# A change to a kernel

A Trainium2 kernel in Tile for eight cores. Each change is traced through the code before it is run; then its result is given, and at the end why.

## The inputs

From the reference program:

~~~python
kernel_name = 'mk_adj_preln_d1_adj_r2_a637f5'
_drawn_inputs = setup_float32
def setup_float32(seed: int=0):
    np.random.seed(seed)
    _w = jnp.asarray
    def _rec_inputs():
        import jax
        import jax.numpy as jnp
        _gk = jax.random.key(0)
        x = -0.0005207 + 1.001 * jax.random.normal(jax.random.fold_in(_gk, 1), (4096, 256), jnp.float32)
        _a = jax.random.bernoulli(jax.random.fold_in(_gk, 2), 0.00390625, (4096, 4096))
        _af = _a.astype(jnp.float32)
        adj = _af
        return (x, adj)
    x, adj = _rec_inputs()
    def _L0_gnn_setup():
        import jax, jax.numpy as jnp
        import numpy as np
        N = 2048
        INPUT_DIM = 256
        KEY_DIM = 64
        OUT_DIM = 256
        N_HEADS = 8
        IDENTITY_BIAS = 0.01
        MASK_VAL = 1e+16
        def _xavier(key, shape, gain=np.sqrt(2.0)):
            std = gain * np.sqrt(2.0 / (shape[-2] + shape[-1]))
            return jax.random.normal(key, shape, dtype=jnp.float32) * np.float32(std)
        key = jax.random.key(0)
        kx, ka, kk, kq, kv, ko = jax.random.split(key, 6)
        node_matrix = jax.random.normal(kx, (N, INPUT_DIM), dtype=jnp.float32)
        adjacency_matrix = jax.random.bernoulli(ka, 0.01, (N, N)).astype(jnp.float32)
        Wks = _xavier(kk, (N_HEADS, INPUT_DIM, KEY_DIM))
        Wqs = _xavier(kq, (N_HEADS, INPUT_DIM, KEY_DIM))
        Wvs = _xavier(kv, (N_HEADS, INPUT_DIM, KEY_DIM))
        Wo = _xavier(ko, (N_HEADS, KEY_DIM, OUT_DIM))
        return {'node_matrix': node_matrix, 'adjacency_matrix': adjacency_matrix, 'Wks': Wks, 'Wqs': Wqs, 'Wvs': Wvs, 'Wo': Wo}
    _L0_gnn_all = _L0_gnn_setup()
    _L0_gnn_in = {k: v for k, v in _L0_gnn_all.items() if k in ('Wks', 'Wqs', 'Wvs', 'Wo')}
    del _L0_gnn_all
    return {'x': x, 'adj': adj, 'L0_gnn_Wks': _L0_gnn_in['Wks'], 'L0_gnn_Wqs': _L0_gnn_in['Wqs'], 'L0_gnn_Wvs': _L0_gnn_in['Wvs'], 'L0_gnn_Wo': _L0_gnn_in['Wo']}
def setup_float32(seed=0):
    import zlib
    import numpy as np
    out = dict(_drawn_inputs(seed))
    spreads = {}
    factors = {}
    for name, (base, spread) in spreads.items():
        noise = np.random.default_rng([zlib.crc32(name.encode()), seed]).standard_normal(out[name].shape)
        drawn = base * np.exp(spread * noise) if base else spread * noise
        out[name] = jnp.asarray(drawn.astype(out[name].dtype))
    for name, factor in factors.items():
        out[name] = (out[name] * factor).astype(out[name].dtype)
    return out
def setup_inputs():
    return {k: jnp.asarray(v).astype(jnp.bfloat16) for k, v in setup_float32(0).items()}
~~~

## The kernel

This version passes the check below.

~~~python
from contextlib import ExitStack
import concourse.bass as bass
import concourse.tile as tile
from concourse import mybir
from concourse.masks import make_identity
BF = mybir.dt.bfloat16
F32 = mybir.dt.float32
ACTF = mybir.ActivationFunctionType
ALU = mybir.AluOpType
AX = mybir.AxisListType
H, D, KD, NQ, NK = 8, 256, 64, 512, 4096
NS = 8
VW = 129
EXP001 = 1.0100501670841680
PBUFS = 9
def input_shard_spec():
    rows = (("core_a", "core_b", "hbm"), None)
    return {"x": rows, "adj": rows}
def kernel(tc, ins, outs):
    with ExitStack() as ctx:
        body(tc, ins, outs, ctx)
def body(tc, ins, outs, ctx):
    nc = tc.nc
    x, adj = ins["x"], ins["adj"]
    wk, wq, wv, wo = (ins["L0_gnn_" + n] for n in ("Wks", "Wqs", "Wvs", "Wo"))
    out = outs[0]
    groups = [list(range(8))]
    const = ctx.enter_context(tc.tile_pool(name="const", bufs=1))
    work = ctx.enter_context(tc.tile_pool(name="work", bufs=2))
    stage = ctx.enter_context(tc.tile_pool(name="stage", bufs=6))
    ppool = ctx.enter_context(tc.tile_pool(name="p", bufs=PBUFS))
    spsum = ctx.enter_context(tc.tile_pool(name="s", bufs=2, space=bass.MemoryType.PSUM))
    opsum = ctx.enter_context(tc.tile_pool(name="o", bufs=2, space=bass.MemoryType.PSUM))
    ctx.enter_context(tc.manual_schedule())
    def after(a, b, reason):
        tc.add_manual_dep(a.ins, b.ins.name,
                          mybir.DependencyInfo(mybir.DependencyClass.Sync, mybir.DependencyReason.DATA),
                          reason=reason)
    x_sb = const.tile([128, 4, D], BF, name="x_sb")
    nc.sync.dma_start(out=x_sb[:], in_=x[:, :].rearrange("(t p) d -> p t d", p=128))
    wk_sb = const.tile([128, H, 2, KD], BF, name="wk_sb")
    wq_sb = const.tile([128, H, 2, KD], BF, name="wq_sb")
    wv_sb = const.tile([128, H, 2, KD], BF, name="wv_sb")
    for w_sb, w in ((wk_sb, wk), (wv_sb, wv), (wq_sb, wq)):
        nc.sync.dma_start(out=w_sb[:].rearrange("p h c k -> p h (c k)"),
                          in_=w[:, :, :].rearrange("h (p c) k -> p h (c k)", c=2))
    adjn, adj_dma = [], []
    def load_adj(b):
        a = stage.tile([128, 4, NQ], BF, name=f"adjn{b}", tag="stage")
        adj_dma.append(nc.sync.dma_start(
            out=a[:], in_=adj[:, b * NQ:(b + 1) * NQ].rearrange("(t p) c -> p t c", p=128)))
        adjn.append(a)
    load_adj(0)
    load_adj(1)
    epst = const.tile([128, 1], F32, name="epst")
    nc.vector.memset(epst[:], 1e-5)
    warm = const.tile([128, 1], F32, name="warm")
    nc.scalar.activation(out=warm[:], in_=epst[:], func=ACTF.Sqrt)
    ident = const.tile([128, 128], BF, name="ident")
    make_identity(nc, ident[:])
    eye = const.tile([128, 128], BF, name="eye")
    nc.gpsimd.tensor_scalar(out=eye[:], in0=ident[:], scalar1=EXP001, scalar2=0.0, op0=ALU.mult, op1=ALU.add)
    onehot = const.tile([128, 16], F32, name="onehot")
    nc.gpsimd.memset(onehot[:], 0.0)
    nc.gpsimd.memset(onehot[:, 7:8], 1.0)
    mine = const.tile([128, NS], F32, name="mine")
    pid = nc.vector.partition_id()
    nc.vector.tensor_copy(out=mine[:], in_=onehot[:, bass.ds(7 - pid, NS)])
    k_loc = [const.tile([128, 512], BF, name=f"kl{g}") for g in range(4)]
    v_loc = [const.tile([128, 4, VW], BF, name=f"vl{g}") for g in range(4)]
    k_all = [const.tile([128, NS, 512], BF, name=f"ka{g}") for g in range(4)]
    v_all = [const.tile([128, NS, 4 * VW], BF, name=f"va{g}") for g in range(4)]
    for g in range(4):
        nc.gpsimd.memset(v_loc[g][:, :, 64:65], 1.0)
    stats = const.tile([128, 4, 6], F32, name="stats")
    mv = const.tile([128, 4, 2], F32, name="mv")
    rstd = const.tile([128, 4], F32, name="rstd")
    nmr = const.tile([128, 4], F32, name="nmr")
    h_sb = const.tile([128, 4, D], BF, name="h_sb")
    for t in range(4):
        nc.vector.bn_stats(out=stats[:, t], in_=x_sb[:, t])
    for t in range(4):
        nc.vector.bn_aggr(out=mv[:, t], in_=stats[:, t])
    nc.scalar.activation(out=rstd[:], in_=mv[:, :, 1], func=ACTF.Sqrt, bias=epst[:])
    nc.vector.reciprocal(out=rstd[:], in_=rstd[:])
    nc.vector.scalar_tensor_tensor(out=nmr[:], in0=mv[:, :, 0], scalar=-1.0, in1=rstd[:], op0=ALU.mult, op1=ALU.mult)
    hT = const.tile([128, 2, NQ], BF, name="hT")
    tp = spsum.tile([128, 2, NQ], BF, name="tp", tag="s")
    for t in (0, 2, 1, 3):
        if t < 2:
            nc.vector.tensor_scalar(out=h_sb[:, t], in0=x_sb[:, t], scalar1=mv[:, t, 0:1], scalar2=rstd[:, t:t + 1],
                                    op0=ALU.subtract, op1=ALU.mult)
        else:
            nc.scalar.activation(out=h_sb[:, t], in_=x_sb[:, t], func=ACTF.Identity, scale=rstd[:, t:t + 1],
                                 bias=nmr[:, t:t + 1])
        hv = h_sb[:, t].rearrange("p (d c) -> p c d", c=2)
        for c in range(2):
            nc.tensor.transpose(tp[:, c, t * 128:(t + 1) * 128], hv[:, c], ident[:])
    nc.vector.tensor_scalar_max(out=hT[:, 0], in0=tp[:, 0], scalar1=0.0)
    nc.scalar.activation(out=hT[:, 1], in_=tp[:, 1], func=ACTF.Relu)
    nc.scalar.activation(out=warm[:], in_=epst[:], func=ACTF.Exp)
    qT = const.tile([128, H, NQ], BF, name="qT")
    def copy(eng, out, in_):
        return nc.scalar.copy(out=out, in_=in_) if eng is nc.scalar else eng.tensor_copy(out=out, in_=in_)
    def k_pair(g, eng):
        ps = opsum.tile([128, 2, 256], F32, name="kps", tag="o")
        for hh in range(2):
            for c in range(2):
                for par in range(2):
                    rhs = hT[:, c].rearrange("p (j r i) -> p r j i", j=2, r=2)[:, par]
                    nc.tensor.matmul(ps[par * 64:(par + 1) * 64, hh], lhsT=wk_sb[:, 2 * g + hh, c], rhs=rhs,
                                     start=(c == 0), stop=(c == 1))
        return copy(eng, k_loc[g][:], ps[:].rearrange("p h k -> p (h k)"))
    def v_pair(g, eng):
        ps = opsum.tile([128, 4, 2, 64], F32, name="vps", tag="o")
        for l in range(4):
            for c in range(2):
                nc.tensor.matmul(ps[:, l], lhsT=hT[:, c, l * 128:(l + 1) * 128],
                                 rhs=wv_sb[:, 2 * g:2 * g + 2, c], start=(c == 0), stop=(c == 1))
        o = v_loc[g][:]
        copy(eng, o[:, :, 0:64], ps[:, :, 0])
        return copy(eng, o[:, :, 65:129], ps[:, :, 1])
    def q_head(h, eng):
        ps = opsum.tile([128, NQ], F32, name="qps", tag="o")
        for c in range(2):
            for par in range(2):
                nc.tensor.matmul(ps[par * 64:(par + 1) * 64], lhsT=wq_sb[:, h, c], rhs=hT[:, c],
                                 start=(c == 0), stop=(c == 1))
        if eng is nc.scalar:
            nc.scalar.mul(out=qT[:, h], in_=ps[:], mul=KD ** -0.5)
        else:
            nc.vector.tensor_scalar_mul(out=qT[:, h], in0=ps[:], scalar1=KD ** -0.5)
    mT = const.tile([128, 32 * NQ + NQ], BF, name="mT")
    def mask(s):
        ps = spsum.tile([128, 4, NQ], BF, name="mps", tag="s")
        for l in range(4):
            for t in range(4):
                nc.tensor.transpose(ps[:, l, t * 128:(t + 1) * 128],
                                    adjn[s][:, t, l * 128:(l + 1) * 128], ident[:])
        nc.vector.tensor_copy(out=mT[:, s * 2048:(s + 1) * 2048], in_=ps[:].rearrange("p l q -> p (l q)"))
        dg = mT[:, s * 2048:s * 2048 + 2560].rearrange("p (l q) -> p l q", l=4)[:, :, 0:128]
        nc.vector.scalar_tensor_tensor(out=dg, in0=eye[:].unsqueeze(1).broadcast_to([128, 4, 128]),
                                       scalar=mine[:, s:s + 1], in1=dg, op0=ALU.mult, op1=ALU.max)
    def send(dst, src, sem):
        n = cc.remote_dma_broadcast_einops(dst[:], src, remote_sem=cc.sems[sem], repeat="R p f -> S p R f")
        cc.wait_inc(cc.sems[sem], n, acquire=[dst[:]])
        return cc.last_trigger
    def send_k(g):
        return send(k_all[g], k_loc[g][:], g)
    def send_v(g):
        return send(v_all[g], v_loc[g][:].rearrange("p l k -> p (l k)"), 4 + g)
    wo_sb = const.tile([128, 4, D], BF, name="wo_sb")
    cctx = tc.collective(replica_groups=groups, shared_outs=[t[:] for t in k_all + v_all], sems=8)
    cc = cctx.__enter__()
    k_pair(0, nc.vector)
    t0 = send_k(0)
    v_pair(0, nc.scalar)
    send_v(0)
    for b in range(2, 8):
        load_adj(b)
        after(adj_dma[b], t0, "queue behind the first exchange")
    nc.sync.dma_start(out=wo_sb[:], in_=wo[:, :, :].rearrange("(g h) k o -> (h k) g o", h=2))
    q_head(0, nc.vector)
    q_head(1, nc.scalar)
    mask(0)
    k_pair(1, nc.scalar)
    v_pair(1, nc.scalar)
    mask(1)
    k_pair(2, nc.scalar)
    v_pair(2, nc.scalar)
    k_pair(3, nc.scalar)
    v_pair(3, nc.scalar)
    for h in range(2, H):
        q_head(h, nc.scalar if h < 4 else nc.vector)
    units = [(h, 0, 4, [[kt] for kt in range(a, min(a + 3, 32))]) for h in range(H - 1) for a in range(0, 32, 3)]
    banks = [[8 * e + 2 * i + par for i in range(4)] for e in range(4) for par in range(2)]
    units += [(H - 1, t, t + 1, banks[a:a + 3]) for t in range(4) for a in range(0, 8, 3)]
    onat = [const.tile([128, 4, 128], BF, name=f"onat{g}") for g in range(4)]
    on = [const.tile([128, NQ], BF, name=f"on{g}") for g in range(4)]
    acc = const.tile([128, 4, D], F32, name="acc")
    fin = const.tile([128, 4, D], BF, name="fin")
    o_ps, s_of, p_of = {}, {}, {}
    def qk(n):
        h, t0, t1, bk = units[n]
        g, w = h // 2, (t1 - t0) * 128
        ps = spsum.tile([128, 1536], F32, name="sps", tag="s")
        for i in range(len(bk[0])):
            for k, kts in enumerate(bk):
                s, l = divmod(kts[i], 4)
                par, j = l % 2, l // 2
                r = slice(par * 64, par * 64 + 64)
                c0 = (h % 2) * 256 + j * 128
                nc.tensor.matmul(ps[:, k * 512 + i * w:k * 512 + (i + 1) * w], lhsT=k_all[g][r, s, c0:c0 + 128],
                                 rhs=qT[r, h, t0 * 128:t1 * 128], start=True, stop=True)
        s_of[n] = ps
    def ex(n):
        m = len(units[n][3]) * 512
        p = ppool.tile([128, 1536], BF, name="pt", tag="p")
        nc.scalar.activation(out=p[:, :m], in_=s_of.pop(n)[:, :m], func=ACTF.Exp)
        p_of[n] = p
    def mul(n, eng):
        h, t0, t1, bk = units[n]
        p = p_of[n]
        if t1 - t0 == 4:
            a, m = bk[0][0], len(bk) * 512
            eng.tensor_tensor(out=p[:, :m], in0=p[:, :m], in1=mT[:, a * NQ:a * NQ + m], op=ALU.mult)
            return
        mk = mT[:, :32 * NQ].rearrange("p (e i r q) -> p e r i q", e=4, i=4, r=2)
        for k, kts in enumerate(bk):
            pf = p[:, k * 512:k * 512 + 512].rearrange("p (i q) -> p i q", i=4)
            eng.tensor_tensor(out=pf, in0=pf, in1=mk[:, kts[0] // 8, kts[0] % 2, :, t0 * 128:t1 * 128], op=ALU.mult)
    def pv(n):
        h, t0, t1, bk = units[n]
        g, w = h // 2, (t1 - t0) * 128
        first, last = bk[0][0] == 0, bk[-1][-1] == 31
        if first:
            o_ps[h, t0] = opsum.tile([128, NQ], F32, name="ops", tag="o")
        o = o_ps[h, t0]
        p = p_of.pop(n)
        mms = [(k, i, kt, t) for k, kts in enumerate(bk) for i, kt in enumerate(kts) for t in range(t1 - t0)]
        for k, i, kt, t in mms:
            s, l = divmod(kt, 4)
            c0, q0 = l * VW + (h % 2) * 64, k * 512 + i * w + t * 128
            nc.tensor.matmul(o[:, t * 65:t * 65 + 65], lhsT=p[:, q0:q0 + 128], rhs=v_all[g][:, s, c0:c0 + 65],
                             start=first and (k, i, kt, t) == mms[0], stop=last and (k, i, kt, t) == mms[-1])
        if last:
            norm(h, t0, t1)
        return last
    def norm(h, t0, t1):
        n = t1 - t0
        o = o_ps[h, t0][:, :n * 65].rearrange("p (t k) -> p t k", k=65)
        sc, vc = (64, 0) if h % 2 == 0 else (0, 1)
        rc = work.tile([128, 4], F32, name="rc")
        nc.vector.reciprocal(out=rc[:, :n], in_=o[:, :, sc])
        nc.vector.tensor_tensor(out=onat[h // 2][:, t0:t1, (h % 2) * 64:(h % 2) * 64 + 64], in0=o[:, :, vc:vc + 64],
                                in1=rc[:, :n].unsqueeze(2).broadcast_to([128, n, 64]), op=ALU.mult)
    def flip(h, t0, t1):
        g, n = h // 2, t1 - t0
        ps = o_ps[h, t0][:].bitcast(BF)
        for t in range(t0, t1):
            nc.tensor.transpose(ps[:, (t - t0) * 128:(t - t0 + 1) * 128], onat[g][:, t], ident[:])
        nc.vector.tensor_copy(out=on[g][:, t0 * 128:t1 * 128], in_=ps[:, :n * 128])
    def proj(g0, g1, t0, t1, key, base, dst):
        n = t1 - t0
        ps = o_ps[key][:].rearrange("p (t d) -> p t d", d=D)[:, 2 - n:]
        for t in range(t0, t1):
            for g in range(g0, g1):
                nc.tensor.matmul(ps[:, t - t0], lhsT=on[g][:, t * 128:(t + 1) * 128], rhs=wo_sb[:, g],
                                 start=(g == g0), stop=(g == g1 - 1))
        nc.vector.tensor_add(out=dst[:, t0:t1], in0=ps, in1=base[:, t0:t1])
    extra = {}
    def at(i, f, *a):
        extra.setdefault(i, []).append((f, a))
    for s in range(2, 8):
        at((s - 2) * 1 + 1, mask, s)
    for g in range(1, 4):
        at(11 * (g - 1) + 2, send_k, g)
        at(11 * (g - 1) + 2, send_v, g)
    N = len(units)
    im = ip = 0
    for i in range(N + 12):
        if i < N:
            if i == 0:
                qk(0)
            if i + 1 < N:
                qk(i + 1)
            ex(i)
        for f, a in extra.get(i, []):
            f(*a)
        mlag, plag = (2, 6) if i < 11 else (0, 5) if i < 22 else (0, 3)
        while im <= min(i - mlag, N - 1):
            mul(im, nc.gpsimd if im % 7 == 3 and im < N - 6 else nc.vector)
            im += 1
        while ip <= min(i - plag, N - 1):
            h, q0, q1, _ = units[ip]
            if pv(ip):
                if h == 7:
                    at(i + 1, flip, h, q0, q1)
                    at(i + 1, proj, 3, 4, q0, q1, (h, q0), acc, fin)
                elif h % 2 == 1:
                    at(i + 2, flip, h, 0, 4)
                if h == 5:
                    at(i + 4, proj, 0, 3, 0, 2, (5, 0), x_sb, acc)
                    at(i + 6, proj, 0, 3, 2, 4, (5, 0), x_sb, acc)
            ip += 1
    cctx.__exit__(None, None, None)
    every = [stage.tile([128, NS, D], BF, name=f"every{i}", tag="stage") for i in range(4)]
    ov = out[:, :].rearrange("(r t p) d -> p r t d", r=8, p=128)
    with tc.collective(replica_groups=groups, shared_outs=[e[:] for e in every], sems=4) as cc:
        for t in range(4):
            cc.remote_dma_broadcast_einops(every[t][:], fin[:, t], remote_sem=cc.sems[t], repeat="R p f -> S p R f")
        for t in range(4):
            cc.wait_inc(cc.sems[t], 16, acquire=[every[t][:]])
    for t in range(4):
        nc.sync.dma_start(out=ov[:, :, t], in_=every[t][:])
~~~

## The check

Each version is built for the chip and then run in the instruction-level simulator with its race detector on. The run must end, and the outputs must be finite and agree with the reference within bounds. A version can fail by a data race, a semaphore race, a deadlock, NaN or inf, wrong values, a read of memory that it has not written, or a refusal by the build. The simulator fills memory that was never written with NaN and refuses most reads of bytes that still belong to an earlier tile. Tile gives a tile its slot at its first write; tiles of one tag take their slots in the order in which the code first writes them, while other ready work may be reordered; a deadlock over slots is found when the kernel is built.

## Change 1, to the kernel above

~~~diff
--- before.py
+++ after.py
@@ -12,7 +12,7 @@
 NS = 8
 VW = 129
 EXP001 = 1.0100501670841680
-PBUFS = 9
+PBUFS = 8
 def input_shard_spec():
     rows = (("core_a", "core_b", "hbm"), None)
     return {"x": rows, "adj": rows}
@@ -41,34 +41,37 @@
     wk_sb = const.tile([128, H, 2, KD], BF, name="wk_sb")
     wq_sb = const.tile([128, H, 2, KD], BF, name="wq_sb")
     wv_sb = const.tile([128, H, 2, KD], BF, name="wv_sb")
-    for w_sb, w in ((wk_sb, wk), (wv_sb, wv), (wq_sb, wq)):
-        nc.sync.dma_start(out=w_sb[:].rearrange("p h c k -> p h (c k)"),
-                          in_=w[:, :, :].rearrange("h (p c) k -> p h (c k)", c=2))
+    def load_w(h0, h1):
+        for w_sb, w in ((wk_sb, wk), (wv_sb, wv), (wq_sb, wq)):
+            nc.sync.dma_start(out=w_sb[:, h0:h1].rearrange("p h c k -> p h (c k)"),
+                              in_=w[h0:h1].rearrange("h (p c) k -> p h (c k)", c=2))
+    load_w(0, 2)
     adjn, adj_dma = [], []
     def load_adj(b):
-        a = stage.tile([128, 4, NQ], BF, name=f"adjn{b}", tag="stage")
+        a = stage.tile([128, 5, NQ], BF, name=f"adjn{b}", tag="stage")
         adj_dma.append(nc.sync.dma_start(
-            out=a[:], in_=adj[:, b * NQ:(b + 1) * NQ].rearrange("(t p) c -> p t c", p=128)))
+            out=a[:, 0:4], in_=adj[:, b * NQ:(b + 1) * NQ].rearrange("(t p) c -> p t c", p=128)))
         adjn.append(a)
-    load_adj(0)
-    load_adj(1)
+    for b in range(3):
+        load_adj(b)
     epst = const.tile([128, 1], F32, name="epst")
     nc.vector.memset(epst[:], 1e-5)
     warm = const.tile([128, 1], F32, name="warm")
     nc.scalar.activation(out=warm[:], in_=epst[:], func=ACTF.Sqrt)
     ident = const.tile([128, 128], BF, name="ident")
     make_identity(nc, ident[:])
-    eye = const.tile([128, 128], BF, name="eye")
-    nc.gpsimd.tensor_scalar(out=eye[:], in0=ident[:], scalar1=EXP001, scalar2=0.0, op0=ALU.mult, op1=ALU.add)
     onehot = const.tile([128, 16], F32, name="onehot")
     nc.gpsimd.memset(onehot[:], 0.0)
     nc.gpsimd.memset(onehot[:, 7:8], 1.0)
     mine = const.tile([128, NS], F32, name="mine")
-    pid = nc.vector.partition_id()
-    nc.vector.tensor_copy(out=mine[:], in_=onehot[:, bass.ds(7 - pid, NS)])
+    pid = nc.gpsimd.partition_id()
+    nc.gpsimd.tensor_copy(out=mine[:], in_=onehot[:, bass.ds(7 - pid, NS)])
+    mineg = const.tile([128, NS], F32, name="mineg")
+    nc.gpsimd.tensor_scalar(out=mineg[:], in0=mine[:], scalar1=-1.0, scalar2=0.0, op0=ALU.mult, op1=ALU.add)
     k_loc = [const.tile([128, 512], BF, name=f"kl{g}") for g in range(4)]
     v_loc = [const.tile([128, 4, VW], BF, name=f"vl{g}") for g in range(4)]
-    k_all = [const.tile([128, NS, 512], BF, name=f"ka{g}") for g in range(4)]
+    k_all = [const.tile([128, NS, 512], BF, name=f"ka{g}") for g in range(1, 4)]
+    k_head = [const.tile([128, NS, 256], BF, name=f"kh{h}") for h in range(2)]
     v_all = [const.tile([128, NS, 4 * VW], BF, name=f"va{g}") for g in range(4)]
     for g in range(4):
         nc.gpsimd.memset(v_loc[g][:, :, 64:65], 1.0)
@@ -86,8 +89,8 @@
     nc.vector.scalar_tensor_tensor(out=nmr[:], in0=mv[:, :, 0], scalar=-1.0, in1=rstd[:], op0=ALU.mult, op1=ALU.mult)
     hT = const.tile([128, 2, NQ], BF, name="hT")
     tp = spsum.tile([128, 2, NQ], BF, name="tp", tag="s")
-    for t in (0, 2, 1, 3):
-        if t < 2:
+    for t in (0, 3, 1, 2):
+        if t < 3:
             nc.vector.tensor_scalar(out=h_sb[:, t], in0=x_sb[:, t], scalar1=mv[:, t, 0:1], scalar2=rstd[:, t:t + 1],
                                     op0=ALU.subtract, op1=ALU.mult)
         else:
@@ -110,7 +113,11 @@
                     rhs = hT[:, c].rearrange("p (j r i) -> p r j i", j=2, r=2)[:, par]
                     nc.tensor.matmul(ps[par * 64:(par + 1) * 64, hh], lhsT=wk_sb[:, 2 * g + hh, c], rhs=rhs,
                                      start=(c == 0), stop=(c == 1))
-        return copy(eng, k_loc[g][:], ps[:].rearrange("p h k -> p (h k)"))
+        if g == 0:
+            copy(nc.vector, k_loc[0][:, 0:256], ps[:, 0])
+            copy(nc.scalar, k_loc[0][:, 256:512], ps[:, 1])
+        else:
+            copy(eng, k_loc[g][:], ps[:].rearrange("p h k -> p (h k)"))
     def v_pair(g, eng):
         ps = opsum.tile([128, 4, 2, 64], F32, name="vps", tag="o")
         for l in range(4):
@@ -131,47 +138,55 @@
         else:
             nc.vector.tensor_scalar_mul(out=qT[:, h], in0=ps[:], scalar1=KD ** -0.5)
     mT = const.tile([128, 32 * NQ + NQ], BF, name="mT")
-    def mask(s):
-        ps = spsum.tile([128, 4, NQ], BF, name="mps", tag="s")
-        for l in range(4):
+    def diag(s):
+        dm = work.tile([128, 128], BF, name="dm")
+        nd = work.tile([128, 128], BF, name="nd")
+        nc.gpsimd.tensor_scalar(out=dm[:], in0=ident[:], scalar1=mine[:, s:s + 1], scalar2=EXP001,
+                                op0=ALU.mult, op1=ALU.mult)
+        nc.gpsimd.tensor_scalar(out=nd[:], in0=ident[:], scalar1=mineg[:, s:s + 1], scalar2=1.0,
+                                op0=ALU.mult, op1=ALU.add)
+        v = dgv(adjn[s])
+        for c, op in ((nd, ALU.mult), (dm, ALU.add)):
+            nc.gpsimd.tensor_tensor(out=v, in0=v, in1=c[:].unsqueeze(1).broadcast_to([128, 4, 128]), op=op)
+    def dgv(a):
+        return a[:, 0:5].rearrange("p t c -> p (t c)")[:, 0:2560].rearrange("p (t c) -> p t c", t=4)[:, :, 0:128]
+    def mask(s, half):
+        ps = opsum.tile([128, 2, NQ], BF, name="mps", tag="o")
+        for l in range(2):
             for t in range(4):
-                nc.tensor.transpose(ps[:, l, t * 128:(t + 1) * 128],
-                                    adjn[s][:, t, l * 128:(l + 1) * 128], ident[:])
-        nc.vector.tensor_copy(out=mT[:, s * 2048:(s + 1) * 2048], in_=ps[:].rearrange("p l q -> p (l q)"))
-        dg = mT[:, s * 2048:s * 2048 + 2560].rearrange("p (l q) -> p l q", l=4)[:, :, 0:128]
-        nc.vector.scalar_tensor_tensor(out=dg, in0=eye[:].unsqueeze(1).broadcast_to([128, 4, 128]),
-                                       scalar=mine[:, s:s + 1], in1=dg, op0=ALU.mult, op1=ALU.max)
+                k0 = (2 * half + l) * 128
+                nc.tensor.transpose(ps[:, l, t * 128:(t + 1) * 128], adjn[s][:, t, k0:k0 + 128], ident[:])
+        o = s * 2048 + half * 1024
+        nc.vector.tensor_copy(out=mT[:, o:o + 1024], in_=ps[:].rearrange("p l q -> p (l q)"))
     def send(dst, src, sem):
         n = cc.remote_dma_broadcast_einops(dst[:], src, remote_sem=cc.sems[sem], repeat="R p f -> S p R f")
         cc.wait_inc(cc.sems[sem], n, acquire=[dst[:]])
         return cc.last_trigger
     def send_k(g):
-        return send(k_all[g], k_loc[g][:], g)
+        return send(k_all[g - 1], k_loc[g][:], g)
     def send_v(g):
         return send(v_all[g], v_loc[g][:].rearrange("p l k -> p (l k)"), 4 + g)
+    def send_kh(h):
+        return send(k_head[h], k_loc[0][:, h * 256:(h + 1) * 256], 8 * h)
     wo_sb = const.tile([128, 4, D], BF, name="wo_sb")
-    cctx = tc.collective(replica_groups=groups, shared_outs=[t[:] for t in k_all + v_all], sems=8)
+    cctx = tc.collective(replica_groups=groups, shared_outs=[t[:] for t in k_head + k_all + v_all], sems=9)
     cc = cctx.__enter__()
-    k_pair(0, nc.vector)
-    t0 = send_k(0)
+    diag(0)
+    diag(1)
+    k_pair(0, None)
+    t0 = send_kh(0)
     v_pair(0, nc.scalar)
+    diag(2)
     send_v(0)
-    for b in range(2, 8):
+    for b in range(3, 8):
         load_adj(b)
         after(adj_dma[b], t0, "queue behind the first exchange")
+    load_w(2, 8)
     nc.sync.dma_start(out=wo_sb[:], in_=wo[:, :, :].rearrange("(g h) k o -> (h k) g o", h=2))
     q_head(0, nc.vector)
-    q_head(1, nc.scalar)
-    mask(0)
-    k_pair(1, nc.scalar)
-    v_pair(1, nc.scalar)
-    mask(1)
-    k_pair(2, nc.scalar)
-    v_pair(2, nc.scalar)
-    k_pair(3, nc.scalar)
-    v_pair(3, nc.scalar)
-    for h in range(2, H):
-        q_head(h, nc.scalar if h < 4 else nc.vector)
+    for s in range(2):
+        mask(s, 0)
+        mask(s, 1)
     units = [(h, 0, 4, [[kt] for kt in range(a, min(a + 3, 32))]) for h in range(H - 1) for a in range(0, 32, 3)]
     banks = [[8 * e + 2 * i + par for i in range(4)] for e in range(4) for par in range(2)]
     units += [(H - 1, t, t + 1, banks[a:a + 3]) for t in range(4) for a in range(0, 8, 3)]
@@ -180,6 +195,11 @@
     acc = const.tile([128, 4, D], F32, name="acc")
     fin = const.tile([128, 4, D], BF, name="fin")
     o_ps, s_of, p_of = {}, {}, {}
+    def kt_of(h, r, s, j):
+        if h < 2:
+            return k_head[h][r, s, j * 128:j * 128 + 128]
+        c0 = (h % 2) * 256 + j * 128
+        return k_all[h // 2 - 1][r, s, c0:c0 + 128]
     def qk(n):
         h, t0, t1, bk = units[n]
         g, w = h // 2, (t1 - t0) * 128
@@ -189,8 +209,7 @@
                 s, l = divmod(kts[i], 4)
                 par, j = l % 2, l // 2
                 r = slice(par * 64, par * 64 + 64)
-                c0 = (h % 2) * 256 + j * 128
-                nc.tensor.matmul(ps[:, k * 512 + i * w:k * 512 + (i + 1) * w], lhsT=k_all[g][r, s, c0:c0 + 128],
+                nc.tensor.matmul(ps[:, k * 512 + i * w:k * 512 + (i + 1) * w], lhsT=kt_of(h, r, s, j),
                                  rhs=qT[r, h, t0 * 128:t1 * 128], start=True, stop=True)
         s_of[n] = ps
     def ex(n):
@@ -248,31 +267,51 @@
                 nc.tensor.matmul(ps[:, t - t0], lhsT=on[g][:, t * 128:(t + 1) * 128], rhs=wo_sb[:, g],
                                  start=(g == g0), stop=(g == g1 - 1))
         nc.vector.tensor_add(out=dst[:, t0:t1], in0=ps, in1=base[:, t0:t1])
-    extra = {}
+    todo = [(i + 1, True, mask, 2 + i // 2, i % 2) for i in range(12)]
+    todo += [(i - 2, False, diag, i) for i in range(3, 8)] + [(5, False, send_kh, 1)]
+    for i, g in ((9, 1), (24, 2), (44, 3)):
+        todo += [(i, True, k_pair, g, nc.vector), (i + 1, True, v_pair, g, nc.vector),
+                 (i + 1, False, send_k, g), (i + 1, False, send_v, g)]
+    todo += [(i, True, q_head, h, nc.vector) for i, h in ((6, 1), (18, 2), (28, 3), (39, 4), (50, 5), (61, 6), (72, 7))]
+    todo.sort(key=lambda e: e[0])
+    live = set()
+    done = {}
     def at(i, f, *a):
-        extra.setdefault(i, []).append((f, a))
-    for s in range(2, 8):
-        at((s - 2) * 1 + 1, mask, s)
-    for g in range(1, 4):
-        at(11 * (g - 1) + 2, send_k, g)
-        at(11 * (g - 1) + 2, send_v, g)
+        done.setdefault(i, []).append((f, a))
     N = len(units)
     im = ip = 0
     for i in range(N + 12):
+        if i == 0:
+            qk(0)
+        if i + 1 < N:
+            qk(i + 1)
         if i < N:
-            if i == 0:
-                qk(0)
-            if i + 1 < N:
-                qk(i + 1)
             ex(i)
-        for f, a in extra.get(i, []):
+        for f, a in done.get(i, []):
             f(*a)
-        mlag, plag = (2, 6) if i < 11 else (0, 5) if i < 22 else (0, 3)
+        bank = 0
+        while todo and todo[0][0] <= i:
+            if todo[0][1]:
+                if bank or len(live) > 1:
+                    break
+                bank = 1
+            e = todo.pop(0)
+            e[2](*e[3:])
+        if i < 14:
+            mlag, plag = 3, 7
+        elif i < 30:
+            mlag, plag = 1, 5
+        elif i < N - 12:
+            mlag, plag = 0, 3
+        else:
+            mlag, plag = 0, 1
         while im <= min(i - mlag, N - 1):
-            mul(im, nc.gpsimd if im % 7 == 3 and im < N - 6 else nc.vector)
+            mul(im, nc.gpsimd if im % (3 if im < 22 else 7) == 2 and im < N - 6 else nc.vector)
             im += 1
         while ip <= min(i - plag, N - 1):
             h, q0, q1, _ = units[ip]
+            if h not in live:
+                live.add(h)
             if pv(ip):
                 if h == 7:
                     at(i + 1, flip, h, q0, q1)
@@ -282,7 +321,11 @@
                 if h == 5:
                     at(i + 4, proj, 0, 3, 0, 2, (5, 0), x_sb, acc)
                     at(i + 6, proj, 0, 3, 2, 4, (5, 0), x_sb, acc)
+                at(i + (0 if h % 2 == 0 else 6 if h == 5 else 2), live.discard, h)
+                if h % 2 == 0:
+                    live.discard(h)
             ip += 1
+    assert not todo
     cctx.__exit__(None, None, None)
     every = [stage.tile([128, NS, D], BF, name=f"every{i}", tag="stage") for i in range(4)]
     ov = out[:, :].rearrange("(r t p) d -> p r t d", r=8, p=128)
~~~

### Trace

1. Hunks, in order.
- `PBUFS` goes 9 to 8 (tag "p").
- Weights load in two parts, `load_w(0, 2)` and later `load_w(2, 8)`.
- Stage tiles become `[128, 5, NQ]`, with rows 0:4 loaded; three adjacency loads run early.
- `eye` goes, `mine` moves to gpsimd, and `mineg` is new.
- `k_all` loses group 0, and two `k_head` tiles replace it.
- The layer-norm tile order becomes 0, 3, 1, 2.
- `k_pair(0)` splits its copy between two engines.
- `diag` patches the adjacency before the transposes. `mask(s, half)` moves from tag "s" to tag "o" and writes 1024 columns of `mT`.
- `send_kh` is added, with 9 semaphores.
- `kt_of` picks the key tile.
- The loop gets a `todo` list, a `live` set, at most one PSUM job per trip, and new lags.

2. Space. Stage is 6 x 5120 = 30,720 bytes. "p" is 8 x 3072 = 24,576. The constants come to about 145,000: `mT` 33,792, `k_head` plus `k_all` 32,768, `v_all` 33,024, `qT` 8192, the rest small. The total is near 201,000, against roughly 208 KiB (212,992) usable, so more than 10,000 bytes remain. PSUM is 2 x 3 banks for "s" and 2 x 1 for "o". `mps` is 2 x 512 x 2 = 2048 bytes, one bank.

3. `dgv`: 2560 elements split as 4 x 640, first 128 of each. Offsets are 0, 640, 1280 and 1920, the last ending at 2048. Is the unwritten fifth row read? No: 2048 is where row 4 begins, and `[:, :, 0:128]` stops there. Offset t*640 = t*512 + t*128 is the diagonal block.

4. `diag` arithmetic. `nd` is 1 - ident*mine and `dm` is ident*mine*1.01. On the own shard the diagonal becomes adj*0 + 1.01, elsewhere adj*1 + 0. The old `max` with a 0/1 adjacency gave the same. All operands are SBUF, which GpSimd may access; the copy out of PSUM in `mask` stays on vector.

5. "p" slots. With `plag` 7, trip i has tiles i-7..i unfinished: eight. `ex(8)` reuses tile 0, whose `pv(0)` was issued in trip 7. Eight slots suffice.

6. Semaphores. `send_kh(0)` uses 0, `send_kh(1)` uses 8, `send_k` 1..3 and `send_v` 4..7. Nine indices for `sems=9`, one send each. `send_k(g)` targets `k_all[g - 1]` and `kt_of` reads `k_all[h // 2 - 1]`, so the names agree.

7. Stage rotation. Loads 6 and 7 need `adjn` 0 and 1 free, and their last readers are the pre-loop `mask(0, 1)` and `mask(1, 1)`, which need only loads 0 and 1, `diag` and `hT`-side work. `load_w(2, 8)` queues behind them on sync and first serves `k_pair(1)` in the loop. `q_head(1)` uses head 1 from `load_w(0, 2)`. No cycle appears.

8. `pv` timing. Trips under 14 have lag 7, under 30 lag 5, under 77 lag 3, then 1 (N = 77 + 12 = 89). Head 0 opens in trip 7 and closes in 15; head 1 in 16 and 26; head 5 in 58 and 68; head 6 in 69 and 77. Is "o" ever overcommitted? After trip 27 heads 1 and 2 both hold a slot, but `flip` of head 1 and its discard run first in trip 28. In trips 70 to 73 heads 5 and 6 are both live, and `len(live) > 1` holds back `q_head(7)`, due at 72, until 74. `qk(77)` is issued in trip 76, so that is early enough. Head 7's tiles open after the flip and projection of the preceding one.

9. The `todo` list by hand. The stable sort puts masks first at equal times:
- 1: `mask(2,0)`, `diag(3)`; 2: `mask(2,1)`, `diag(4)`; 3: `mask(3,0)`, `diag(5)`; 4: `mask(3,1)`, `diag(6)`.
- 5: `mask(4,0)`, `diag(7)`, `send_kh(1)`.
- 6: `mask(4,1)`, `q_head(1)`; 7: `mask(5,0)`; 8: `mask(5,1)`.
- 9: `mask(6,0)`, `k_pair(1)`; 10: `mask(6,1)`, `v_pair(1)`, sends; 11: `mask(7,0)`; 12: `mask(7,1)`.

Under `if bank or len(live) > 1: break` only one True entry goes per trip. Trips 1 to 5 keep time. Trip 6 issues `mask(4,1)` and breaks on `q_head(1)`. Then 7: `q_head(1)`; 8: `mask(5,0)`; 9: `mask(5,1)`; 10: `mask(6,0)`; 11: `k_pair(1)`; 12: `mask(6,1)`; 13: `v_pair(1)` and sends; 14: `mask(7,0)`; 15: `mask(7,1)`.

10. Do the multiplies follow their masks? `mul` runs after the todo work, with `mlag` 3 below trip 14, so `mul(n)` is in trip n+3 and reads key tiles 3n..3n+2. `mask(s, half)` writes tiles 4s+2half and the next.
- `mul(2)`, trip 5: tiles 6-8; tile 8 from trip 1.
- `mul(5)`, trip 8: 15-17; 16 and 17 from trip 5.
- `mul(6)`, trip 9: 18-20; 20 from trip 8.
- `mul(7)`, trip 10: 21-23; 22 and 23 from trip 9.
- `mul(8)`, trip 11: 24-26. Tiles 24 and 25 come from trip 10, but 26 belongs to `mask(6, 1)`, issued in trip 12.

11. Does any other line write tile 26 earlier? `mT` is a single const tile, and its only remaining writer is `nc.vector.tensor_copy(out=mT[:, o:o + 1024], ...)` in `mask`. The range 13312..13823 is therefore unwritten when `mul(8)` (on gpsimd, as 8 % 3 == 2) is traced. Tile derives dependencies from code order, so the later copy becomes a write after this read; it is not a producer the read waits for.

12. The same recurs. `mul(9)` in trip 12 reads 27-29 while 28 and 29 arrive in trip 14. `mul(10)` in trip 13 reads 30 and 31, which arrive in trip 15. From trip 14 on `mul(11)` starts head 1 at tile 0, and the remaining trips find every tile written by the time they reach it.

13. The other deadlines hold: `q_head(2)` in 18 against `qk(22)` in 21; group 1 sends in 13; `q_head(4)` in 39 against 43; group 3 sends in 45 against 65.

14. Weighing. The slot, semaphore and space questions closed. The displaced masks are certain on every schedule: `q_head(1)` and `k_pair(1)` each take a trip's single PSUM turn, so three multiplies read never-written bytes of `mT`. That memory holds NaN, which would spread through head 0's products, but the unwritten read comes first. The forecast is failure by that read.

Verdict before the run: it reads memory that it has not written, or goes out of bounds (chance of passing: 4 in 100).

### Result

The version read memory that it had not written, or went out of bounds.

~~~text
concourse.bass_interp.WorkerFailure: Worker process crashed during simulation: 1 (exit code 1), 2 (exit code 1), 3 (exit code 1), 4 (exit code 1), 5 (exit code 1), 6 (exit code 1), 7 (exit code 1), 8 (exit code 1)
Worker 1 raised RuntimeError: Attempt to read data for sbuf tensor mT_201 (id: 43) accessed memory that's partially uninitialized
(The other workers' errors are in this exception's `raised`, and on stderr.)
~~~

## Trying a fix

Steps 9 to 12 found it: `mT_201` in the message is `mT`, "partially uninitialized" because `mul(8)` has tiles 24 and 25 but not 26. `k_pair(1)` and `v_pair(1)` take trips 11 and 13; moving both behind `mask(7, 1)` frees those turns. Worker 1 and id 43 add nothing.

~~~diff
--- before.py
+++ after.py
@@ -270,5 +270,5 @@
     todo = [(i + 1, True, mask, 2 + i // 2, i % 2) for i in range(12)]
     todo += [(i - 2, False, diag, i) for i in range(3, 8)] + [(5, False, send_kh, 1)]
-    for i, g in ((9, 1), (24, 2), (44, 3)):
+    for i, g in ((14, 1), (24, 2), (44, 3)):
         todo += [(i, True, k_pair, g, nc.vector), (i + 1, True, v_pair, g, nc.vector),
                  (i + 1, False, send_k, g), (i + 1, False, send_v, g)]
~~~

With `q_head(1)` in trip 7, masks for tiles 26, 28 and 30 land in trips 11, 12 and 13, each before its multiply. Group 1 uses trips 14 and 15 with only head 0 live, and its sends in 15 precede `qk(22)` in trip 21. No space or slot is added. The remaining risk is a fault in later exchanges or values that the crash hid. Chance of passing: 87 in 100.

The patched version passed the check.

The run confirms that moving group 1 from trip 9 to 14 cures the read; the patched version was not run on a chip. The moved `v_pair(1)` and its two sends run in trip 15 instead of 13, two trips less ahead of `qk(22)`. `mul(8)`, `mul(9)` and `mul(10)` each still run in the trip of their last mask, so another job that takes a PSUM turn and is due in trips 1 to 11 would bring the fault back.

## Why change 1 failed

Bytes of a tile that a multiply reads must be written by an instruction earlier in program order; the code breaks that rule for `mT`, and the message reports such a read. Tile would order the later copy after the read. The kernel before the change placed `mask(2)` to `mask(7)` at fixed trips 1 to 6, with no turn to lose. A chip (not run) would be harmed: the failing order multiplies head 0's key tiles 26 and 28 to 31 by bytes not yet written.

The trace in hindsight. The forecast was right. Steps 9 to 11 decided it: the queue by hand, then tile 26 read in trip 11 against its write in trip 12. The doubts closed in steps 5, 6 and 7 on slots, semaphores and stage rotation are supported by the patched version, which keeps those lines. Its multiplies and `pv` keep their lags, so the eight "p" slots fare as counted.

To carry over. When producers move into a rationed job queue while consumers keep a fixed lag, run the queue trip by trip with its displaced jobs and compare each consumer's last tile with the trip that writes it.
